# A change to a kernel

A Trainium2 kernel in raw Bass. Each change is traced through the code before it is run; then its result is given, and at the end why.

## The inputs

From the reference program:

~~~python
kernel_name = 'mk_flamingo_gated_d2_seqx_r8_d89b05'
~~~

The reference program's inputs, by name, type and shape:

~~~text
x: float32 [16, 64, 256]
ctx_2048: float32 [16, 64, 256]
mask_BxS2_ik0: int32 [16, 64]
g_xattn: float32 [2]
g_ffn: float32 [2]
L0_xattn_Wq: float32 [256, 256]
L0_xattn_bq: float32 [256]
L0_xattn_Wk: float32 [256, 256]
L0_xattn_bk: float32 [256]
L0_xattn_Wv: float32 [256, 256]
L0_xattn_bv: float32 [256]
L0_xattn_Wo: float32 [256, 256]
L0_xattn_bo: float32 [256]
L0_xattn_ln_gamma: float32 [256]
L0_xattn_ln_beta: float32 [256]
L0_xattn_residual_scale: float32 []
L0_ffn_rw1: float32 [256, 128]
L0_ffn_rw2: float32 [128, 8]
L0_ffn_w1: float32 [8, 256, 1024]
L0_ffn_b1: float32 [8, 1024]
L0_ffn_w2: float32 [8, 1024, 256]
L0_ffn_b2: float32 [8, 256]
L1_ffn_gate_weight: float32 [64, 256]
L1_ffn_inv_mapping: int32 [8, 8]
L1_ffn_mask_up_W: float32 [8, 256, 8]
L1_ffn_gate_W: float32 [8, 176, 256]
L1_ffn_gate_qa: float32 [8, 8, 8, 256]
L1_ffn_gate_qb: float32 [8, 8, 176, 8]
L1_ffn_gate_scale: float32 [8, 176]
L1_ffn_up_W: float32 [8, 176, 256]
L1_ffn_up_qa: float32 [8, 8, 8, 256]
L1_ffn_up_qb: float32 [8, 8, 176, 8]
L1_ffn_up_scale: float32 [8, 176]
L1_ffn_down_W: float32 [8, 256, 176]
L1_ffn_down_qa: float32 [8, 8, 8, 176]
L1_ffn_down_qb: float32 [8, 8, 256, 8]
L1_ffn_down_scale: float32 [8, 256]
L1_ffn_sh_gate_W: float32 [352, 256]
L1_ffn_sh_up_W: float32 [352, 256]
L1_ffn_sh_down_W: float32 [256, 352]
~~~

## The kernel

This version passes the check below. Parts that the changes do not touch are left out, as marked.

~~~python
from contextlib import ExitStack
import concourse.bass as bass
from concourse import mybir
ALU = mybir.AluOpType
ACT = mybir.ActivationFunctionType
AX = mybir.AxisListType
F32 = mybir.dt.float32
F32R = mybir.dt.float32r
I32 = mybir.dt.int32
ds = bass.ds
P = 128
B, S, D = 16, 64, 256
T = B * S
NT = T // P
KT = D // P
NH, HD = 16, 16
HT = P // HD
HP = NH // 2
# ... lines 19 to 25 left out
NSLOT, CAP, ST = 15, 255, 256
NS = 2
KR = K1 * R1
CH = 512
NCH = T // CH
TC = CH // P
# ... lines 32 to 35 left out
CLIP = 50.0
QSCALE = 1.0 / float(HD) ** 0.5
RES_MAX = 0.3
WX, WL, WD, WA, WN = 0, 1024, 1408, 1920, 2176
SD, SN = 3 * P * KT, 3 * P * KT + 2 * D
# ... lines 41 to 43 left out
XC, XR = 4, 2
NR = P // 32
# ... lines 46 to 53 left out
def apart(engine, turns):
    engine.sem_inc(turns, 1)
def each(ap, n):
    p, a = ap.shape
    return ap.unsqueeze(2).broadcast_to([p, a, n])
# ... lines 59 to 61 left out
def build(nc, x_in, ctxT_in, ctxTt_in, ctx2_in, mask_in, gx_in, gf_in, wq_in, wk_in, wv_in, wo_in, bqk_in,
          rows_in, rs_in, rw1_in, rw2_in, w1_in, b1_in, w2_in, b2_in, gw_in, inv_in, mu_in, wf_in, sc_in,
          ws_in, out):
    with ExitStack() as ctx:
        psum = [ctx.enter_context(nc.psum_tensor(f"bank{i}", [P, 512], F32)) for i in range(8)]
        def buf(name, shape, dt=F32, where=ctx):
            return where.enter_context(nc.sbuf_tensor(name, shape, dt))
        def sem(name):
            return ctx.enter_context(nc.semaphore(name))
        x = buf("x", [P, NT, D])
# ... lines 72 to 78 stand in the diff
        var = buf("var", [P, NT])
        mhalf = buf("mhalf", [P, NT])
        raw = buf("raw", [P, 2 * 2048])
        whi = buf("whi", [P, 2, 4096], F32R)
        wlo = buf("wlo", [P, 2, 4096], F32R)
        wts = buf("wts", [P, NT, 2, E0])
# ... lines 85 to 108 left out
        def split_keys(pool, keysT, kx, kx_ready, b, j, mask):
            for k in range(KT):
                keys = keysT[:, k, ds(b * S, S)]
                nc.gpsimd.tensor_tensor(kx[:, j, k, :, :], rows(keys, mask.shape[1]), each(mask, S), ALU.mult
                                        ).then_inc(kx_ready, 1)
        def over_tiles(engine, step, unrolled=False):
            def body(it, last):
                for s in range(XR):
                    after = [(XR * it + s + d, (s + d) % XR) for d in range(3)]
                    step(*(None if last and s + d >= XR else after[d] for d in range(3)))
            if unrolled:
                for it in range(NT // XR - 1):
                    body(it, False)
            else:
                with engine.Fori(0, NT // XR - 1) as it:
                    body(it, False)
            body(NT // XR - 1, True)
        class Norm:
# ... lines 127 to 133 left out
            def statistics(self, dve, v, scale2=None, src=None, before=None, stats_done=False):
                src = x if src is None else src
                for half in range(2):
                    tiles = slice(half * NT // 2, (half + 1) * NT // 2)
# ... lines 138 to 151 left out
            def power(self, pool):
                for half in range(2):
                    tiles = slice(half * NT // 2, (half + 1) * NT // 2)
# ... lines 155 to 157 left out
            def normalise(self, dve, src=None):
                src = x if src is None else src
                for t in range(NT):
                    if t % (NT // 2) == 0:
                        dve.wait_ge(self.rstd_ready, self.halves + t // (NT // 2) + 1)
                    nc.vector.tensor_scalar(self.hn[:, t, :], src[:, t, :], mv[:, t, 0:1], rstd[:, t:t + 1],
                                            ALU.subtract, ALU.mult).then_inc(self.rows_ready, 1)
            def transpose(self, pe):
                for t in range(NT):
                    pe.wait_ge(self.rows_ready, self.tiles + t + 1)
                    for k in range(KT):
                        at = k * 2 * P + (t % 2) * P
                        last = nc.tensor.transpose(psum[t // 2][:, at:at + P], self.hn[:, t, k * P:(k + 1) * P],
# ... lines 171 to 176 left out
        far = buf("far", [P, S], F32, s46)
        lo_b = buf("lo_b", [P, S], F32, s46)
# ... lines 179 to 194 left out
        with ExitStack() as s1:
            def buf1(name, shape, dt=F32):
                return buf(name, shape, dt, s1)
            kT = buf1("kT", [P, KT, T])
            qT = buf1("qT", [P, KT, T])
            oT = buf1("oT", [P, KT, T])
            wo = buf1("wo", [P, KT, D])
            wv = buf1("wv", [P, KT, D])
            lrow = buf1("lrow", [P, 4, D])
# ... lines 204 to 210 stand in the diff
            ld = {n: sem(f"ld_{n}") for n in ("wk", "wqk", "rest", "small", "mask")}
            ld_x, ld_ctx = [sem(f"ld_x{h}") for h in range(2)], [sem(f"ld_ctx{h}") for h in range(2)]
            const_ready, cst_zero = sem("const_ready"), sem("cst_zero")
            act_step = sem("act_step1")
            n1 = Norm(hn, 0, 0)
            k_done, q_done, h_ready = sem("k_done"), sem("q_done"), sem("h_ready")
            with ExitStack() as s1a:
# ... lines 218 to 226 left out
                with nc.Block() as block:
                    @block.sync
                    def _(sp):
# ... lines 230 to 241 left out
                        for h in range(2):
                            sp.dma_start(mraw[h * S:(h + 1) * S, :], mask_in).then_inc(ld["mask"], 16)
# ... lines 244 to 250 left out
                    def _(pool):
# ... lines 252 to 256 left out
                        g(nc.gpsimd.memset(hmask[:, :], 1.0))
# ... lines 258 to 261 left out
                        g(nc.gpsimd.affine_select(out=hmask[:, :], in_=hmask[:, :], compare_op=ALU.is_ge, fill=0.0,
                                                  base=0, pattern=[[-HD, HT]], channel_multiplier=1))
                        g.wait()
                        g(nc.gpsimd.affine_select(out=hmask[:, :], in_=hmask[:, :], compare_op=ALU.is_ge, fill=0.0,
                                                  base=HD - 1, pattern=[[HD, HT]], channel_multiplier=-1))
                        g.wait()
                        g(nc.gpsimd.tensor_tensor(pmask[:, 0:4], hmask[:, 0:4], hmask[:, 4:8], ALU.add))
                        g.wait()
                        g(nc.gpsimd.tensor_tensor(pmask[:, 4:6], pmask[:, 0:2], pmask[:, 2:4], ALU.add))
                        n1.power(pool)
                        nc.gpsimd.memset(vx[:, :, :, :], 0.0).then_inc(vx_zero, 1)
                        for h in range(2):
                            pool.wait_ge(vx_zero, h + 1)
                            nc.gpsimd.memset(vx[h * S:(h + 1) * S, :, :, h * VC + HD:h * VC + HD + 1], 1.0
                                             ).then_inc(vx_zero, 1)
                        pool.wait_ge(vx_zero, 3)
# ... lines 278 to 284 stand in the diff
                        n1.statistics(dve, v, before=lambda half: dve.wait_ge(ld_x[half], 16))
                        dve.wait_ge(ld["mask"], 32)
                        v(nc.vector.tensor_copy(mflt[:, :], mraw[:, :]))
                        v.wait()
                        v(nc.vector.tensor_scalar(mcol[:, 0, :], mflt[:, :], 0.5, None, ALU.is_gt))
                        dve.wait_ge(ld["small"], 48)
                        v(nc.vector.tensor_scalar(rs2[:, 0:1], rsr[:, :], 0.0, RES_MAX, ALU.max, ALU.min))
                        v.wait()
                        v(nc.vector.tensor_scalar(mcol[:, 1, :], mcol[:, 0, :], -1.0, CLIP, ALU.add, ALU.mult))
# ... lines 294 to 318 left out
                    def _(act):
                        a = Steps(act, act_step)
                        for c in range(NCH):
                            cols = slice(c * CH, (c + 1) * CH)
# ... lines 323 to 331 left out
                        for c in range(NCH):
                            for m in range(KT):
                                act.wait_ge(k_done, c * KT + m + 1)
                                a(nc.scalar.activation(kT[:, m, c * CH:(c + 1) * CH], psum[4 + m * NCH + c][:, :],
# ... lines 336 to 339 left out
                        for m in range(KT):
                            for c in range(NCH):
                                act.wait_ge(q_done, m * NCH + c + 1)
                                nc.scalar.activation(qT[:, m, c * CH:(c + 1) * CH], psum[m * NCH + c][:, :],
                                                     ACT.Identity, bias=bqk[:, 0, m:m + 1], scale=QSCALE)
            with ExitStack() as s2:
                cv = buf("cv", [P, XR, KT, P], F32, s2)
                sc = buf("sc", [P, XC, CH], F32, s2)
                pt = buf("pt", [P, XC, CH], F32, s2)
                rc = buf("rc", [P, XR, NH], F32, s2)
                o = buf("o", [P, XR, NH, HD], F32, s2)
                cv_in = [sem(f"cv_in{j}") for j in range(XR)]
                v_done, vx_ready, s_done, sc_ready = sem("v_done"), sem("vx_ready"), sem("s_done"), sem("sc_ready")
                p_ready, pv_done, rc_ready, o_ready = sem("p_ready"), sem("pv_done"), sem("rc_ready"), sem("o_ready")
                o_turned, o_copied = sem("o_turned"), sem("o_copied")
                NI = B // XC
                with nc.Block() as block:
                    @block.sync
                    def _(sp):
                        with sp.Fori(0, NI) as it:
                            for j in range(XR):
                                sp.wait_ge(v_done, XR * it + j + 1)
                                sp.dma_start(cv[:, j, :, :],
                                             ctxTt_in[ds(XR * it + j, 1)].rearrange("o (k p) c -> p (o k) c", p=P)
                                             ).then_inc(cv_in[j], 16)
                    @block.gpsimd
                    def _(pool):
# ... lines 367 to 373 stand in the diff
                        pe.sem_inc(s_done, XC)
                        def values(tile):
                            n, s = tile
                            pe.wait_ge(o_copied, n + 1)
                            pe.wait_ge(cv_in[s], 16 * ((n - s) // XR) + 16 if isinstance(n, int)
                                       else (n - s) * (16 // XR) + 16)
                            for k in range(KT):
                                last = nc.tensor.matmul(psum[s][:, 0:D], cv[:, s, k, :], wv[:, k, :],
                                                        start=(k == 0), stop=(k == KT - 1))
# ... lines 383 to 398 stand in the diff
                            pe.wait_ge(o_ready, n + 1)
                            pe.wait_ge(vx_ready, 2 * (2 * n + 2))
                            pe.wait_ge(p_ready, 2 * n + 2 + XC)
                            for hp in range(HP):
                                for h in range(2):
                                    j = 2 * s + h
                                    last = nc.tensor.matmul(psum[6 + s][h * S:(h + 1) * S, hp * 2 * VC:(hp + 1) * 2 * VC],
                                                            pt[:, j, hp * S:(hp + 1) * S], vx[:, j, hp, :],
                                                            start=True, stop=True)
                                    if hp == HP - 1:
                                        last.then_inc(pv_done, 1)
                        def turn(tile):
                            n, s = tile
                            pe.wait_ge(o_ready, n + 1 + XR)
                            for k in range(KT):
                                last = nc.tensor.transpose(psum[s][:, k * P:(k + 1) * P],
                                                           o[:, s, k * HT:(k + 1) * HT, :].rearrange(
                                                               "p h d -> p (h d)"), ident[:, :])
                            last.then_inc(o_turned, 1)
                        def step(tile, nxt, _):
                            if nxt is not None:
                                scores(nxt)
                            product(tile)
                            if nxt is not None:
                                values(nxt)
                            pe.wait_ge(vx_ready, 4 * (tile[0] + 1))
# ... lines 425 to 434 stand in the diff
                            dve.wait_ge(v_done, n + 1 + XR)
                            dve.wait_ge(pv_done, 2 * n + 2)
                            for g in range(2):
                                bank = psum[s][:, 0:D].rearrange("p (q h d) -> p q h d", h=2, d=HD)
                                own = slice(g * S, (g + 1) * S)
                                for h in range(2):
                                    nc.vector.tensor_tensor(
                                        vx[h * S:(h + 1) * S, 2 * s + g, :, h * VC:h * VC + HD], bank[own, :, h, :],
                                        lrow[own, 0, :].rearrange("p (q h d) -> p q h d", h=2, d=HD)[:, :, h, :],
# ... lines 444 to 453 stand in the diff
                            dve.wait_ge(pv_done, 2 * n + 2 + XC)
                            dve.wait_ge(o_ready, n + 1)
                            heads = psum[6 + s][:, 0:HP * 2 * VC].rearrange("p (h c) -> p h c", c=VC)
                            nc.vector.reciprocal(rc[:, s, :], heads[:, :, HD]).then_inc(rc_ready, 1)
                            dve.wait_ge(rc_ready, n + 1)
                            dve.wait_ge(o_turned, n + 1)
                            nc.vector.tensor_tensor(o[:, s, :, :], heads[:, :, 0:HD], each(rc[:, s, :], HD),
                                                    ALU.mult).then_inc(o_ready, 1)
                        def step(tile, nxt, _):
# ... lines 463 to 469 left out
                        over_tiles(dve, step)
                    @block.scalar
                    def _(act):
                        nc.scalar.preload_act_table(ACT.Exp)
                        act.sem_inc(p_ready, XC)
                        act.sem_inc(pv_done, XC)
                        act.sem_inc(o_turned, XR)
                        act.sem_inc(o_copied, XR)
                        def exponentials(tile):
# ... lines 479 to 485 stand in the diff
                                                     scale=mcol[:, 0, ds(b, 1)]).then_inc(p_ready, 1)
                        def step(tile, nxt, _):
                            if nxt is not None:
                                exponentials(nxt)
                            n, s = tile
                            act.wait_ge(o_turned, n + 1 + XR)
                            apart(act, turns)
                            nc.scalar.activation(oT[:, :, ds(n * P, P)],
# ... lines 494 to 496 left out
                        over_tiles(act, step)
            with ExitStack() as s3:
# ... lines 499 to 509 left out
                with nc.Block() as block:
# ... lines 511 to 515 left out
                    def _(pool):
# ... lines 517 to 528 left out
                        for n, part in enumerate((order[:, 0:E0, :], order[:, E0:, :])):
                            nc.gpsimd.affine_select(out=part, in_=part, compare_op=ALU.is_ge, fill=0.0, base=n - 1,
# ... lines 531 to 557 left out
                    def _(dve):
# ... lines 559 to 570 left out
                        for t in range(NT):
                            v(nc.vector.scalar_tensor_tensor(dl[:, t, :], dl[:, t, :], mv[:, t, 0:1], gm[:, 0, :],
                                                             ALU.subtract, ALU.mult))
# ... lines 574 to 584 left out
                    def _(act):
                        for j in range(4):
                            cols = slice(2 * P * j, 2 * P * (j + 1))
# ... lines 588 to 597 left out
        with ExitStack() as s4:
# ... lines 599 to 608 left out
            W1, W2 = slice(0, 2048), slice(2048, 4096)
# ... lines 610 to 621 left out
            with nc.Block() as block:
                @block.sync
                def _(sp):
# ... lines 625 to 631 left out
                    for i in range(NSLOT):
# ... lines 633 to 636 left out
                        sp.dma_start(raw1[s].rearrange("p (k i) -> p k i", k=KT),
                                     w1_in[ds(e, 1)].rearrange("o (k p) i -> p (o k) i", p=P)
# ... lines 639 to 641 left out
                        sp.dma_start(raw2[s].rearrange("p (c d) -> p c d", c=C0),
                                     w2_in[ds(e, 1)].rearrange("o (c p) d -> p (o c) d", p=P)
# ... lines 644 to 646 left out
                        sp.dma_start(b1s[:, i % 4, :], b1_in[:, ds(e * C0, C0)]).then_inc(b1_sem[i % 4], 16)
# ... lines 648 to 657 left out
                def _(pool):
                    for n, part in enumerate((xhi, xlo)):
                        nc.gpsimd.memset(part[:, :, :, ST - 1:ST].bitcast(F32), 0.0).then_inc(col_zero, 1)
# ... lines 661 to 664 left out
                    for h in range(2):
                        for bound, fill in ((far, -FAR), (lo_b, MASKED)):
                            part = bound[h * S:(h + 1) * S, :]
                            g(nc.gpsimd.affine_select(out=part, in_=part, compare_op=ALU.is_ge, fill=fill, base=0,
                                                      pattern=[[-1, S]], channel_multiplier=1))
# ... lines 670 to 677 left out
                def _(pe):
# ... lines 679 to 688 left out
                    def turn(i):
# ... lines 690 to 693 left out
                        for t in range(2):
                            for k in range(KT):
                                at = k * ST + t * P
                                last = nc.tensor.transpose(turn_bank(i)[:, at:at + P], xs[:, s, t, k * P:(k + 1) * P],
                                                           ident[:, :])
                        last.then_inc(x_turned, 1)
                    def hidden(i):
# ... lines 701 to 705 left out
                        for m in range(C0):
# ... lines 707 to 710 left out
                            for k in range(KT):
                                at = k * I0 + m * P
                                for w, a in ((wlo, xhi), (whi, xlo), (whi, xhi)):
                                    last = nc.tensor.matmul(psum[b][:, half:half + ST], w[:, s, at:at + P],
# ... lines 715 to 718 left out
                    def output(i):
# ... lines 720 to 723 left out
                        for t in range(2):
                            n = 0
                            for m in range(C0):
                                if t == 0 and m % 2 == 0:
                                    pe.wait_ge(split_ready, 4 * i + m // 2 + 1)
                                at = 2048 + m * D
                                for h, w in ((hlo, whi), (hhi, wlo), (hhi, whi)):
                                    last = nc.tensor.matmul(y_bank(i)[:, t * D:(t + 1) * D],
                                                            h[:, s, m, t * P:(t + 1) * P], w[:, s, at:at + D],
# ... lines 733 to 744 left out
                def _(act):
# ... lines 746 to 761 left out
                    def gelu(i):
# ... lines 763 to 766 left out
                        for b in range(4):
# ... lines 768 to 770 left out
                            for half in range(2):
                                m, cols = 2 * b + half, slice(half * ST, (half + 1) * ST)
# ... lines 773 to 794 left out
                def _(dve):
                    v = dve_steps
                    def choose():
                        logits = psum[6][:, 0:NT * E0].rearrange("p (t e) -> p t e", e=E0)
                        v(nc.vector.tensor_reduce(t1[:, 0, :], logits, AX.X, ALU.max))
                        v.wait()
                        nc.vector.tensor_tensor(lg[:, :, :], logits, each(t1[:, 0, :], E0), ALU.subtract
# ... lines 802 to 804 left out
                        for k in range(2):
                            v(nc.vector.tensor_reduce(t1[:, 3 + k, :], lg[:, :, :], AX.X, ALU.max))
                            if k == 0:
                                v(nc.vector.tensor_reduce(t1[:, 1, :], lg[:, :, :], AX.X, ALU.add))
                            v.wait()
                            v(nc.vector.tensor_tensor(t8[:, 0, :, :], lg[:, :, :], each(t1[:, 3 + k, :], E0),
# ... lines 811 to 814 left out
                            v(nc.vector.tensor_reduce(t1[:, 5, :], t8[:, 1, :, :], AX.X, ALU.max))
                            v.wait()
                            v(nc.vector.tensor_tensor(oh[:, k, :, :], t8[:, 1, :, :], each(t1[:, 5, :], E0),
# ... lines 818 to 823 left out
                    def position():
                        v(nc.vector.tensor_tensor(runs[:, 0, 4:, :], oh[:, 0, :, :], oh[:, 1, :, :], ALU.add))
                        v.wait()
                        for n, back in enumerate((1, 2, 4)):
                            step = nc.vector.tensor_tensor(runs[:, n + 1, 4:, :], runs[:, n, 4:, :],
                                                           runs[:, n, 4 - back:4 + NT - back, :], ALU.add)
                            v(step) if n < 2 else step.then_inc(runs_ready, 1)
                            v.wait()
                        for k in range(2):
                            nc.vector.tensor_reduce(cnt[:, k, :], oh[:, k, :, :].rearrange("p t e -> p e t"), AX.X,
# ... lines 834 to 837 left out
                        v(nc.vector.tensor_tensor(full[:, :, :], each(total, 5), rows(steps[:, :], E0), ALU.is_gt))
                        v.wait()
                        v(nc.vector.tensor_reduce(fill[:, :], full[:, :, :], AX.X, ALU.add))
# ... lines 841 to 843 left out
                        v(nc.vector.tensor_reduce(place[:, :], span[:, :, :], AX.X, ALU.add))
                        v.wait()
                        v(nc.vector.tensor_tensor(t8[:, 2, :, :], rank, rows(place[:, 0:E0], NT), ALU.add))
                        v(nc.vector.tensor_tensor(under[:, :, :], rows(place[:, E0:2 * E0 - 1], NSLOT),
                                                  each(places[:, :], E0 - 1), ALU.is_le))
# ... lines 849 to 851 left out
                        v(nc.vector.tensor_reduce(whose[:, :], under[:, :, :], AX.X, ALU.add))
                        v.wait()
                        nc.vector.tensor_copy(expert[:, :], whose[:, :]).then_inc(routing_ready, 1)
                        v(nc.vector.tensor_reduce(posf[:, :], sel[:, :, :, :].rearrange("p k t e -> p (k t) e"), AX.X,
# ... lines 856 to 859 left out
                    def weigh():
# ... lines 861 to 868 left out
                        v(nc.vector.tensor_reduce(first[0:E0, 2, 0:1], first[0:E0, 1, :], AX.X, ALU.add))
# ... lines 870 to 875 left out
                        for k in range(2):
                            w = each(t1[:, 6 + k, :], E0)
                            v(nc.vector.tensor_tensor(t8[:, 2 * k, :, :], oh[:, k, :, :], w, ALU.mult))
                            v(nc.vector.tensor_tensor(t8[:, 2 * k + 1, :, :], rows(actv[:, k, :], NT), oh[:, k, :, :],
                                                      ALU.subtract))
# ... lines 881 to 885 left out
                    def w1_split(i):
# ... lines 887 to 892 left out
                        nc.vector.tensor_tensor(wlo[:, s, W1], raw1[s], whi[:, s, W1].bitcast(F32), ALU.subtract
                                                ).then_inc(w1_low, 1)
                    def w2_lo(i):
                        s = i % 2
                        dve.wait_ge(w2_high, i + 1)
                        nc.vector.tensor_tensor(wlo[:, s, W2], raw2[s], whi[:, s, W2].bitcast(F32), ALU.subtract
                                                ).then_inc(w2_low, 1)
                    def x_lo(i):
                        s = i % 2
                        dve.wait_ge(xhi_ready, i + 1)
                        nc.vector.tensor_tensor(xlo[:, s, :, 0:CAP], turn_bank(i)[:, :].rearrange(
                            "p (k t) -> p k t", k=KT)[:, :, 0:CAP], xhi[:, s, :, 0:CAP].bitcast(F32), ALU.subtract
                            ).then_inc(xlo_ready, 1)
                    def split(i):
                        s = i % 2
                        for b in range(4):
                            dve.wait_ge(hi_ready, 4 * i + b + 1)
                            part = slice(2 * b, 2 * b + 2)
                            nc.vector.tensor_tensor(hlo[:, s, part, :].rearrange("p m t -> p (m t)"), ga[:, b, :],
                                                    hhi[:, s, part, :].rearrange("p m t -> p (m t)").bitcast(F32),
                                                    ALU.subtract).then_inc(split_ready, 1)
# ... lines 914 to 927 left out
        with ExitStack() as s5:
            hn = buf("hn5", [P, NT, D], F32, s5)
            ctxT = buf("ctxT5", [P, KT, T], F32, s5)
            qT = buf("qT5", [P, KT, T], F32, s5)
# ... lines 932 to 934 left out
            far_r = buf("far_r", [P, S], F32R, s5)
            ident_r = buf("ident_r", [P, P], F32R, s5)
            kx = buf("kx6", [P, XC, KT, 2, S], F32, s5)
            kx_ready = sem("kx6_ready")
# ... lines 939 to 943 left out
            with nc.Block() as block:
# ... lines 945 to 953 left out
                def _(pool):
# ... lines 955 to 966 left out
                    for j in range(2):
                        split_keys(pool, ctxT, kx, kx_ready, j, j, pmask[:, 4:6])
# ... lines 969 to 1005 left out
                def _(act):
# ... lines 1007 to 1012 left out
                    for j in range(4):
                        nc.scalar.activation(qT[:, :, 2 * P * j:2 * P * (j + 1)], n5.turned_bank(act, j), ACT.Copy,
# ... lines 1015 to 1020 left out
            with ExitStack() as s6:
                cv = buf("cv6", [P, XC, D], F32, s6)
                vx = buf("vx6", [P, XC, HP, 2 * VC], F32, s6)
                sm = buf("sm6", [P, XR, KT, HT, S], F32, s6)
                mx = buf("mx6", [P, XR, KT, HT], F32, s6)
                pt = buf("pt6", [P, XR, HP, P], F32, s6)
                rc = buf("rc6", [P, XR, NH], F32, s6)
                o = buf("o6", [P, XR, NH, HD], F32, s6)
                cv_in = [sem(f"cv6_in{j}") for j in range(XC)]
                vx_zero, mx_ready, vx_ready = sem("vx6_zero"), sem("mx6_ready"), sem("vx6_ready")
                s_done, s_read, e_ready = sem("s6_done"), sem("s6_read"), sem("e6_ready")
                p_turned, pt_ready, pv_done, o_added = sem("p6_turned"), sem("pt6_ready"), sem("pv6_done"), sem("o6_added")
                sub_ready, out_step = sem("sub6_ready"), sem("out_step")
                NI = B // XC
                with nc.Block() as block:
                    @block.sync
                    def _(sp):
                        with sp.Fori(0, NI) as it:
                            for j in range(XC):
                                sp.wait_ge(vx_ready, 2 * (XC * it + j + 1))
                                src = ctx2_in[ds(XC * it + j, 1)].rearrange("o s d -> (o s) d")
                                for h in range(2):
                                    sp.dma_start(cv[h * S:(h + 1) * S, j, :], src).then_inc(cv_in[j], 16)
                    @block.gpsimd
                    def _(pool):
                        for j in range(2, XC):
# ... lines 1047 to 1057 stand in the diff
                                    split_keys(pool, ctxT, kx, kx_ready, 2 * (n + XR) + h, 2 * s + h, pmask[:, 4:6])
                        for h in range(NS):
                            pool.wait_ge(wsh_ready, h + 1)
                            nc.gpsimd.tensor_tensor(wlo[:, h, WN:WN + SN], raw[:, h * SN:(h + 1) * SN],
                                                    whi[:, h, WN:WN + SN].bitcast(F32), ALU.subtract
                                                    ).then_inc(ws_ready, 1)
                    @block.tensor
                    def _(pe):
                        pe.sem_inc(s_done, XC)
                        pe.sem_inc(pv_done, XC)
                        def scores(tile):
                            n, s = tile
                            pe.wait_ge(kx_ready, KT * (2 * n + 2))
                            pe.wait_ge(s_read, NR * (n + 1))
                            for r in range(NR):
                                nc.tensor.matmul(psum[r][:, 0:2 * KT * S], ident_r[:, :], rows(far_r[:, :], 2 * KT),
                                                 start=True, stop=False)
                            for k in range(KT):
                                for h in range(2):
                                    own = slice(h * S, (h + 1) * S)
                                    for r in range(NR):
                                        dims = slice(32 * r, 32 * r + 32)
                                        last = nc.tensor.matmul(psum[r][own, 2 * k * S:2 * (k + 1) * S],
                                                                qT[dims, k, (2 * n + h) * S:(2 * n + h + 1) * S],
                                                                kx[dims, 2 * s + h, k, :, :].rearrange(
                                                                    "p h s -> p (h s)"), start=False, stop=(k == KT - 1))
                            last.then_inc(s_done, 2)
                        def step(tile, nxt, _):
# ... lines 1086 to 1088 left out
                            for k in range(KT):
                                pe.wait_ge(e_ready, KT * n + k + 1 + KT * XR)
                                pe.wait_ge(pt_ready, KT * n + k + 1)
                                for q in range(HP // KT):
                                    last = nc.tensor.transpose(psum[4 + k][:, q * P:(q + 1) * P],
                                                               sm[:, s, k, 2 * q:2 * q + 2, :].rearrange(
# ... lines 1095 to 1098 left out
                            pe.wait_ge(vx_ready, 2 * (2 * n + 2) + 2 * XC)
                            for hp in range(HP):
                                for h in range(2):
                                    last = nc.tensor.matmul(
                                        psum[6 + s][h * S:(h + 1) * S, hp * 2 * VC:(hp + 1) * 2 * VC],
                                        pt[:, s, hp, h * S:(h + 1) * S], vx[:, 2 * s + h, hp, :],
                                        start=True, stop=True)
                                    if hp == HP - 1:
                                        last.then_inc(pv_done, 1)
                        scores((0, 0))
                        over_tiles(pe, step, unrolled=True)
                    @block.vector
                    def _(dve):
                        dve.sem_inc(s_read, NR)
                        dve.sem_inc(o_added, XR)
# ... lines 1114 to 1116 left out
                        for h in range(2):
                            v(nc.vector.memset(vx[h * S:(h + 1) * S, :, :, h * VC + HD:h * VC + HD + 1], 1.0))
                        def masked(tile):
                            n, s = tile
                            dve.wait_ge(p_turned, KT * (n + 1))
                            dve.wait_ge(s_done, 2 * n + 2 + XC)
                            for r in range(NR):
                                part = sm[:, s, :, 2 * r:2 * r + 2, :]
                                nc.vector.tensor_tensor(
                                    part, psum[r][:, 0:2 * KT * S].rearrange("p (k h s) -> p k h s", k=KT, h=2),
# ... lines 1127 to 1135 stand in the diff
                            n, s = tile
                            v = Steps(dve, out_step, n * 2)
                            dve.wait_ge(pv_done, 2 * n + 2 + XC)
                            dve.wait_ge(o_added, n + XR)
                            heads = psum[6 + s][:, 0:HP * 2 * VC].rearrange("p (h c) -> p h c", c=VC)
                            v(nc.vector.reciprocal(rc[:, s, :], heads[:, :, HD]))
                            v.wait()
                            v(nc.vector.tensor_tensor(o[:, s, :, :], heads[:, :, 0:HD], each(rc[:, s, :], HD),
                                                      ALU.mult))
                            v.wait()
                            rows_x = x[:, ds(n, 1), :].rearrange("p o d -> p (o d)")
# ... lines 1147 to 1149 left out
                        over_tiles(dve, step)
                    @block.scalar
                    def _(act):
                        act.sem_inc(e_ready, KT * XR)
                        act.sem_inc(pt_ready, KT)
                        act.sem_inc(p_turned, KT * XR)
                        act.sem_inc(vx_ready, 2 * XC)
                        def values(tile):
                            n, s = tile
                            for g in range(2):
                                j = 2 * s + g
                                act.wait_ge(cv_in[j], 32 * ((n - s) // XR) + 32 if isinstance(n, int)
                                            else (n - s) * (32 // XR) + 32)
                                act.wait_ge(pv_done, 2 * n + g + 1)
                                for h in range(2):
                                    r = slice(h * S, (h + 1) * S)
# ... lines 1166 to 1169 left out
                        def exponentials(tile):
                            n, s = tile
                            for k in range(KT):
                                act.wait_ge(sub_ready, KT * n + k + 1)
                                part = sm[:, s, k, :, :]
                                nc.scalar.activation(part, part, ACT.Exp).then_inc(e_ready, 1)
                        def step(tile, nxt, after):
                            n, s = tile
                            for k in range(KT):
                                act.wait_ge(p_turned, KT * n + k + 1 + KT * XR)
# ... lines 1180 to 1192 left out
                        over_tiles(act, step)
        s46.close()
        with ExitStack() as s7:
# ... lines 1196 to 1212 left out
            def load_group(sp, g):
                sp.dma_start(raw[:, 0:WN], wf_in[ds(g, 1)].rearrange("o p c -> (o p) c")).then_inc(w_loaded, 16)
                for h in range(2):
                    sp.dma_start(scb[h * S:(h + 1) * S, :], sc_in[ds(g, 1), h, :].broadcast_to([S, NSC])
                                 ).then_inc(w_loaded, 16)
                sp.dma_start(mur[:, :], mu_in[ds(g, 1)].rearrange("o r d -> (o r) d")
                             ).then_inc(w_loaded, 16)
            def scale(pool, g):
# ... lines 1221 to 1224 left out
                dn = raw[S:P, WD + D:WD + 2 * D]
                nc.gpsimd.tensor_tensor(dn, dn, scb[S:P, 3 * P:NSC], ALU.mult).then_inc(scaled_ready, 1)
                pool.wait_ge(scaled_ready, g + 1)
            def stack_mixing(pool, g, s):
# ... lines 1229 to 1232 left out
                g_(nc.gpsimd.tensor_tensor(mul_[:, 0, :], mur[:, :], muh[:, :].bitcast(F32), ALU.subtract))
# ... lines 1234 to 1241 left out
            def low_part(pool, g, s, part):
                a, b = WPARTS[part]
                pool.wait_ge(wh_ready, 2 * g + part + 1)
                to = prep_ready if part == 1 else prep_step
                nc.gpsimd.tensor_tensor(wlo[:, s, a:b], raw[:, a:b], whi[:, s, a:b].bitcast(F32), ALU.subtract
                                        ).then_inc(to, 1)
            def high_part(s, part):
                a, b = WPARTS[part]
                nc.scalar.activation(whi[:, s, a:b], raw[:, a:b], ACT.Copy).then_inc(wh_ready, 1)
            with ExitStack() as s7a:
# ... lines 1252 to 1277 left out
                with nc.Block() as block:
# ... lines 1279 to 1284 left out
                    def _(pool):
# ... lines 1286 to 1295 left out
                        pool.sem_inc(iota_ready, 1)
# ... lines 1297 to 1309 left out
                    def _(dve):
# ... lines 1311 to 1334 left out
                        for k in range(KT):
                            dve.wait_ge(nhi_ready, k + 1)
                            nc.vector.tensor_tensor(nlo[:, k, :], hT[:, k, :], nhi[:, k, :].bitcast(F32),
                                                    ALU.subtract).then_inc(nlo_ready, 1)
# ... lines 1339 to 1357 left out
                with nc.Block() as block:
# ... lines 1359 to 1363 left out
                    def _(pool):
                        scale(pool, 0)
                        stack_mixing(pool, 0, 0)
                        for part in range(2):
                            low_part(pool, 0, 0, part)
# ... lines 1369 to 1371 left out
                    def _(pe):
# ... lines 1373 to 1376 left out
                        def hidden(q):
# ... lines 1378 to 1381 left out
                            cols = slice(c * CH, (c + 1) * CH)
                            for j in range(3):
                                ops = []
                                for k in range(KT):
                                    at = WN + (k * 3 + j) * P
                                    ops += [(w[:, h, at:at + P], a[:, k, cols])
                                            for w, a in ((wlo, nhi), (whi, nlo), (whi, nhi))]
                                product(psum[4 + j][:, :], 3 * KT, ops).then_inc(s_t, 1)
                        def down(q):
                            h = q // NCH
                            pe.wait_ge(s_lo, 2 * q + 2)
                            for t in range(TC):
                                if q:
                                    pe.wait_ge(s_acc, TC * (q - 1) + t + 1)
                                tok = slice(t * P, (t + 1) * P)
                                ops = []
                                for m, r in enumerate(UNITS):
                                    at = WN + SD + m * D
                                    ops += [(a[0:r, q % 2, m, tok], w[0:r, h, at:at + D])
                                            for a, w in ((hlo, whi), (hhi, wlo), (hhi, whi))]
                                product(psum[S_BANKS[t]][:, 0:D], 6, ops).then_inc(s_dn, 1)
                        def by_place(c):
# ... lines 1404 to 1409 left out
                            for t in range(TC):
                                at = (c * TC + t) * P
                                last = nc.tensor.matmul(psum[7 * c][:, t * E1:(t + 1) * E1],
                                                        wdT[:, at:at + P], sel[:, :], start=True, stop=True)
# ... lines 1414 to 1435 left out
                    def _(dve):
                        v = v7
                        def split(q):
# ... lines 1439 to 1448 left out
                            for m, r in enumerate(UNITS):
                                dve.wait_ge(s_hi, 2 * q + m + 1)
                                nc.vector.tensor_tensor(hlo[0:r, q % 2, m, :], hf[0:r, m, :],
                                                        hhi[0:r, q % 2, m, :].bitcast(F32), ALU.subtract
# ... lines 1453 to 1463 left out
                        halves = [slice(c * TC, (c + 1) * TC) for c in range(NCH)]
                        for h in halves:
                            v(nc.vector.tensor_reduce(t1[:, 0, h], logits[:, h, :], AX.X, ALU.max))
                            v.wait()
                            nc.vector.tensor_tensor(pr[:, h, :], logits[:, h, :], each(t1[:, 0, h], E1), ALU.subtract
                                                    ).then_inc(lm_ready, 1)
                        for c, h in enumerate(halves):
                            dve.wait_ge(ex_ready, c + 1)
                            v(nc.vector.tensor_reduce(t1[:, 1, h], pr[:, h, :], AX.X, ALU.add))
# ... lines 1473 to 1475 left out
                            v(nc.vector.tensor_tensor(pr[:, h, :], pr[:, h, :], each(t1[:, 2, h], E1), ALU.mult))
# ... lines 1477 to 1490 left out
                        for c, h in enumerate(halves):
# ... lines 1492 to 1496 left out
                            v(nc.vector.tensor_reduce(tg8[:, 0, h, :], f3, AX.X, ALU.add))
# ... lines 1498 to 1502 left out
                            v(nc.vector.tensor_reduce(tg8[:, 1, h, :], z3, AX.X, ALU.max))
                            v.wait()
                            nc.vector.tensor_tensor(zg, zg, each(tg8[:, 1, h, :].rearrange("p t g -> p (t g)"), K1),
                                                    ALU.subtract).then_inc(z_ready, 1)
                        split(1)
                        accumulate(0)
                        for c, h in enumerate(halves):
                            flat, z, f3, z3, zg = views(h)
                            dve.wait_ge(ez_ready, c + 1)
                            v(nc.vector.tensor_reduce(tg8[:, 2, h, :], z3, AX.X, ALU.add))
# ... lines 1513 to 1515 left out
                            v(nc.vector.tensor_tensor(zg, zg, each(tg8[:, 0, h, :].rearrange("p t g -> p (t g)"), K1),
# ... lines 1517 to 1520 left out
                            nc.vector.tensor_tensor(wst[:, h, :, 2 * K1:3 * K1], z3,
                                                    wst[:, h, :, 0:K1].bitcast(F32), ALU.subtract
# ... lines 1523 to 1533 left out
                    def _(act):
# ... lines 1535 to 1546 left out
                        halves = [slice(c * TC, (c + 1) * TC) for c in range(NCH)]
# ... lines 1548 to 1577 left out
            with ExitStack() as s8:
# ... lines 1579 to 1605 left out
                def pair(it, first=False, last=False):
                    seq = [item_of(2 * it + s, s, c) for s in range(2) for c in range(NCH)]
                    before = None if first else item_of(2 * it - 1, 1, NCH - 1)
                    after = None if last else item_of(2 * it + 2, 0, 0)
                    return list(zip([before] + seq[:-1], seq, seq[1:] + [after]))
                def over_items(engine, body):
                    for p, i, n in pair(0, first=True):
# ... lines 1613 to 1621 left out
                with nc.Block() as block:
# ... lines 1623 to 1649 left out
                    def _(pe):
# ... lines 1651 to 1672 left out
                        def body(prev, i, nxt):
# ... lines 1674 to 1706 left out
                            if i is not None:
                                wait(pe, "walo_ready", n + 1)
                                for f, (w, a) in enumerate(((wlo, wahi), (whi, walo), (whi, wahi))):
                                    for j in range(2):
                                        r, at = slice(j * KR, (j + 1) * KR), WL + j * P
# ... lines 1712 to 1735 left out
                    def _(dve):
                        def mix(i):
# ... lines 1738 to 1744 left out
                            for k in range(KT):
                                wait(dve, "xhi_ready", KT * n + k + 1)
                                nc.vector.tensor_tensor(xlo[:, i["c"], k, :], xef[:, k, :], xhi[:, i["c"], k, :].bitcast(F32),
                                                        ALU.subtract).then_inc(q8["xlo_ready"], 1)
# ... lines 1749 to 1758 left out
                        def body(prev, i, nxt):
# ... lines 1760 to 1796 left out
                            if i is not None:
                                wait(dve, "hhi_ready", 2 * n + 1)
                                nc.vector.tensor_tensor(h0lo[:, c, :], h0f, h0hi[:, c, :].bitcast(F32),
                                                        ALU.subtract).then_inc(q8["hlo_ready"], 1)
# ... lines 1801 to 1933 left out
~~~

## The check

Each version is built for the chip and then run in the instruction-level simulator with its race detector on. The run must end, and the outputs must be finite and agree with the reference within bounds. A version can fail by a data race, a semaphore race, a deadlock, NaN or inf, wrong values, a read of memory that it has not written, or a refusal by the build. The simulator fills memory that was never written with NaN and refuses most reads of bytes that still belong to an earlier tile.

## Change 1, to the kernel above

~~~diff
--- before.py
+++ after.py
@@ -72,7 +72,6 @@
         ident = buf("ident", [P, P])
         hmask = buf("hmask", [P, HT])
         tg = buf("tg", [P, 4])
-        pmask = buf("pmask", [P, 6])
         stats = buf("stats", [P, NT, 6])
         mv = buf("mv", [P, NT, 2])
         rstd = buf("rstd", [P, NT])
@@ -204,7 +203,8 @@
             mcol = buf1("mcol", [P, 2, B])
             rs2 = buf1("rs2", [P, 2])
             zrow = buf1("zrow", [P, D])
-            kx = buf1("kx", [P, XC, KT, HT, S])
+            kx = buf1("kx", [P, XC, KT, 2, S])
+            pmask = buf1("pmask", [P, 6])
             kx_ready = sem("kx_ready")
             vx = buf1("vx", [P, XC, HP, 2 * VC])
             vx_zero = sem("vx_zero")
@@ -278,7 +278,7 @@
                         g.wait()
                         pool.wait_ge(act_step, 2 + KT)
                         for j in range(XC):
-                            split_keys(pool, kT, kx, kx_ready, j, j, hmask[:, :])
+                            split_keys(pool, kT, kx, kx_ready, j, j, pmask[:, 4:6])
                     @block.vector
                     def _(dve):
                         v = dve_steps
@@ -367,7 +367,7 @@
                         with pool.Fori(1, NI) as it:
                             for j in range(XC):
                                 pool.wait_ge(s_done, XC * it + j + 1)
-                                split_keys(pool, kT, kx, kx_ready, XC * it + j, j, hmask[:, :])
+                                split_keys(pool, kT, kx, kx_ready, XC * it + j, j, pmask[:, 4:6])
                     @block.tensor
                     def _(pe):
                         pe.sem_inc(v_done, XR)
@@ -383,16 +383,17 @@
                             last.then_inc(v_done, 1)
                         def scores(tile):
                             n, s = tile
+                            pe.wait_ge(sc_ready, NR * n + NR * XR)
                             for h in range(2):
                                 j = 2 * s + h
                                 pe.wait_ge(kx_ready, KT * (2 * n + h + 1))
-                                pe.wait_ge(sc_ready, 2 * n + h + 1)
-                                for hp in range(HP):
-                                    k, q = hp // (HP // KT), 2 * (hp % (HP // KT))
-                                    last = nc.tensor.matmul(psum[2 + j][:, hp * S:(hp + 1) * S],
-                                                            kx[:, j, k, q:q + 2, :],
-                                                            qT[:, k, ds((2 * n + h) * S, S)],
-                                                            start=True, stop=True)
+                                for k in range(KT):
+                                    at = (h * KT + k) * S
+                                    for r in range(NR):
+                                        own = slice(32 * r, 32 * r + 32)
+                                        last = nc.tensor.matmul(psum[2 + r][:, at:at + S], kx[own, j, k, :, :],
+                                                                qT[own, k, ds((2 * n + h) * S, S)],
+                                                                start=True, stop=True)
                                 last.then_inc(s_done, 1)
                         def product(tile):
                             n, s = tile
@@ -425,10 +426,10 @@
                             turn(tile)
                         scores((0, 0))
                         values((0, 0))
-                        over_tiles(pe, step)
+                        over_tiles(pe, step, unrolled=True)
                     @block.vector
                     def _(dve):
-                        dve.sem_inc(sc_ready, XC)
+                        dve.sem_inc(sc_ready, NR * XR)
                         dve.sem_inc(o_ready, XR)
                         def values(tile):
                             n, s = tile
@@ -444,10 +445,13 @@
                                         ALU.add).then_inc(vx_ready, 1)
                         def clip(tile):
                             n, s = tile
-                            for h in range(2):
-                                dve.wait_ge(s_done, 2 * n + h + 1 + XC)
-                                dve.wait_ge(p_ready, 2 * n + h + 1)
-                                nc.vector.tensor_scalar(sc[:, 2 * s + h, :], psum[2 + 2 * s + h][:, :], CLIP, -CLIP,
+                            dve.wait_ge(s_done, 2 * n + 2 + XC)
+                            dve.wait_ge(p_ready, 2 * n + 2)
+                            pair = sc[:, 2 * s:2 * s + 2, :].rearrange("p j (k r q) -> p j k r q", k=KT, r=NR)
+                            for r in range(NR):
+                                part = psum[2 + r][:, 0:2 * KT * S]
+                                nc.vector.tensor_scalar(pair[:, :, :, r, :],
+                                                        part.rearrange("p (j k q) -> p j k q", j=2, k=KT), CLIP, -CLIP,
                                                         ALU.min, ALU.max).then_inc(sc_ready, 1)
                         def divide(tile):
                             n, s = tile
@@ -479,7 +483,7 @@
                             n, s = tile
                             for h in range(2):
                                 b, j = 2 * n + h, 2 * s + h
-                                act.wait_ge(sc_ready, b + 1 + XC)
+                                act.wait_ge(sc_ready, NR * (n + 1) + NR * XR)
                                 act.wait_ge(pv_done, b + 1)
                                 apart(act, turns)
                                 nc.scalar.activation(pt[:, j, :], sc[:, j, :], ACT.Exp, bias=mcol[:, 1, ds(b, 1)],
@@ -1047,11 +1051,6 @@
                             split_keys(pool, ctxT, kx, kx_ready, j, j, pmask[:, 4:6])
                         for n in range(NT):
                             s = n % XR
-                            for k in range(KT):
-                                part = sm[:, s, k, :, :]
-                                pool.wait_ge(mx_ready, n + 1)
-                                nc.gpsimd.tensor_tensor(part, part, each(mx[:, s, k, :], S), ALU.subtract
-                                                        ).then_inc(sub_ready, 1)
                             if n + XR < NT:
                                 pool.wait_ge(s_done, 2 * n + 2 + XC)
                                 for h in range(2):
@@ -1127,9 +1126,13 @@
                                     lo_b[:, :].unsqueeze(1).unsqueeze(1).broadcast_to([P, KT, 2, S]), ALU.max
                                     ).then_inc(s_read, 1)
                             dve.wait_ge(s_read, NR * (n + 2))
-                            nc.vector.tensor_reduce(mx[:, s, :, :].rearrange("p k h -> p (k h)"),
-                                                    sm[:, s, :, :, :].rearrange("p k h s -> p (k h) s"), AX.X, ALU.max
-                                                    ).then_inc(mx_ready, 1)
+                            for k in range(KT):
+                                nc.vector.tensor_reduce(mx[:, s, k, :], sm[:, s, k, :, :], AX.X, ALU.max
+                                                        ).then_inc(mx_ready, 1)
+                            for k in range(KT):
+                                dve.wait_ge(mx_ready, KT * n + k + 1)
+                                nc.vector.tensor_tensor(sm[:, s, k, :, :], sm[:, s, k, :, :], each(mx[:, s, k, :], S),
+                                                        ALU.subtract).then_inc(sub_ready, 1)
                         def step(tile, nxt, _):
                             if nxt is not None:
                                 masked(nxt)
~~~

### Trace

1. The diff, hunk by hunk.
 - The `pmask` buffer leaves the outer `ctx` scope.
 - `kx` of the first attention shrinks from HT = 8 head rows to 2. `pmask` becomes `buf1("pmask", [P, 6])` in scope `s1`.
 - The two `split_keys(pool, kT, ...)` calls take `pmask[:, 4:6]` instead of `hmask`.
 - PE `scores` now uses 32-partition slices, banks 2 to 5 by `r`, and a new `sc_ready` wait.
 - The PE loop is unrolled, and the seed of `sc_ready` becomes NR * XR.
 - `clip` waits for both halves and makes four `tensor_scalar` calls into a rearranged `sc`.
 - `exponentials` gets a new `sc_ready` threshold.
 - In the last attention the Pool subtraction goes. DVE does one reduce and one subtraction per `k`, with `mx_ready` and `sub_ready`.

2. Mask content. `pmask[:, 0:4]` is `hmask[:, 0:4]` + `hmask[:, 4:8]`, and `pmask[:, 4:6]` adds its column pairs. Column 4 therefore holds heads 0, 2, 4, 6 and column 5 the odd ones. Inside a 32-partition slice `r` there are two heads, 2r and 2r+1, so the mask splits them by parity. The old operand was `kx[:, j, k, q:q + 2, :]` with q = 2r. The new slice contracts 32 rows instead of 128, and the dropped rows were zeros. The products agree.

3. Is the first block's mask complete before Pool reads it? The write of `pmask[:, 4:6]` goes through `g(...)`. The context line `g.wait()` stands directly before `pool.wait_ge(act_step, 2 + KT)` and the calls. That closes it for the first use.

4. Layout of scores. A matmul writes `psum[2 + r][:, at:at + S]` with at = (2h + k) * 64, so the columns used are 0 to 255, inside one 2 KiB bank. Bank r holds (j, k, q). The destination `pair` splits 512 as (k, r, q), so a column is k*256 + r*64 + q, which is hp*64 + q with hp = 4k + r. The old hp had k = hp // 4 and q = 2 * (hp % 4). The two layouts match. Each row tile has its own bank, which meets the Trainium skill's PSUM page: different row tiles are not able to access the same PSUM bank at the same time. Each group is a single matmul with start, so clearing bits harms no partial sum.

5. Counts on `sc_ready`. The seed is 4 * 2 = 8 and each clip adds 4. `scores(n)` waits for 4n + 8: tile 0 passes on the seed, tile 1 needs 12 (clip 0), tile 7 needs 36 (clip 6). So the banks are free before they are overwritten. `exponentials(n)` waits for 4(n+1) + 8, which is clip n complete. `clip(n)` waits for `s_done` at 2n + 2 + 4, both halves of tile n, and for `p_ready` at 2n + 2. With seed 4 that means exponentials through tile n-2, the last readers of that half of `sc`. All of these close.

6. Could the tighter `scores` wait make a cycle? PE in step n issues `scores(n+1)`, which needs clip n. Clip n needs scores n from PE step n-1 and exponentials n-2. Those exponentials need `pv_done` at b+1, met by products up to tile n-4 with the seed of 4. None of this needs PE step n. The DVE `step` body is left out, so its internal order is not shown; the printed waits give no cycle.

7. `kx` reuse. Pool waits for `s_done` at 4*it + j + 1 with seed 4, so scores of batch 4(it-1) + j. The increment sits on the last matmul of that batch. The TensorE page states that matmuls complete in program order, row tiles included, so this closes. Unrolling makes n an integer; `values` has the matching integer branch, 16 * ((n - s) // XR) + 16. It gives 16, 16, 32, 32 and so on to 64.

8. Operands of `clip`: both sides are [128, 2, 2, 64], a PSUM fp32 read and an SBUF fp32 write on VectorE. That is legal by the PSUM page. The `kx` shape [P, 4, 2, 2, 64] matches `each(mask, S)` with two columns.

9. Last attention. Tile n reduces twice, bringing `mx_ready` to 2n + 2. The subtraction for k waits for 2n + k + 1: tile 0 waits for 1 and 2, tile 3 for 7 and 8, tile 7 for 15 and 16. The semaphore wait gives the same-engine read after write that the VectorE page requires. `sub_ready` still rises by 2 per tile, and ACT waits for 2n + k + 1. Overwriting `sm` and `mx` at tile n+2 waits for `p_turned` at 2(n+3) = 2n + 6, which with seed 4 includes tile n's transposes. Those follow `e_ready` and so the subtractions. This closes. Pool keeps its `s_done` wait before refilling.

10. Who else reads `pmask`? Two places remain outside `s1`. In the `s5` block stands `split_keys(pool, ctxT, kx, kx_ready, j, j, pmask[:, 4:6])`. In the `s6` block the same operand appears for j from 2 and in the n loop. The old allocation was in `ctx` and lived to the end. The new one is `buf1`, so it enters `s1`, and `with ExitStack() as s1` closes before `with ExitStack() as s4` at the same indentation. The Python name still resolves, but its bytes have been returned.

11. Does anything keep those bytes intact? The printed `s1` buffers before `pmask` take per partition: kT, qT, oT 8 KiB each; wo and wv 2 KiB each; lrow 4 KiB; zrow 1 KiB; kx 4 KiB. That is at least 37 KiB into the released region. Scope `s4` then puts expert buffers such as `xs`, `xhi`, `xlo`, `hhi`, `hlo` and `ga` there. `hhi` and `hlo` hold [P, 2, 8, 256] fp32-sized data, 16 KiB each if shaped as their indexing suggests. The span across the `pmask` bytes is very likely rewritten, though the `s4` allocations are left out. No printed line rewrites `pmask` after `s1`; its only printed writes are in the first block.

12. What is met first? The first late reads are Pool's two calls in the `s5` block. They multiply `ctxT` by bytes that hold an expert-stage tensor's data. Later, cv6 (4 KiB), vx6 and sm6 lie on top of roughly 29 KiB of printed `s5` buffers, so the address can also fall in vx6 or sm6 while DVE or ACT writes them. That would be a race, but it follows the `s5` reads and depends on unseen sizes. If the stale read were tolerated, the masks would be arbitrary and the final scores wrong.

13. Weighing. The attention rewrite in both places closes on every count. The shortened lifetime of `pmask` does not: its readers in `s5` and `s6` are certain on every schedule. The forecast is a refused read of bytes holding another tensor's data. A race in `s6` and wrong values are the weaker alternatives.

Verdict before the run: it reads memory that it has not written, or goes out of bounds (chance of passing: 4 in 100).

### Result

The version read memory that it had not written, or went out of bounds.

~~~text
RuntimeError: Attempt to read data for sbuf tensor pmask (id: 58) accessed memory that's potentially conflicting with
  - ga (line 68, 
~~~

## Trying a fix

Step 10 found this fault. The message names `pmask` and `ga`, one of the expert buffers that step 11 expected over the released bytes; it is cut after line 68, the line inside `buf`. The repair has to keep `pmask` allocated through `s5` and `s6`, so the buffer returns to `ctx`.

~~~diff
--- before.py
+++ after.py
@@ -73,4 +73,5 @@
         hmask = buf("hmask", [P, HT])
         tg = buf("tg", [P, 4])
+        pmask = buf("pmask", [P, 6])
         stats = buf("stats", [P, NT, 6])
         mv = buf("mv", [P, NT, 2])
@@ -205,5 +206,4 @@
             zrow = buf1("zrow", [P, D])
             kx = buf1("kx", [P, XC, KT, 2, S])
-            pmask = buf1("pmask", [P, 6])
             kx_ready = sem("kx_ready")
             vx = buf1("vx", [P, XC, HP, 2 * VC])
~~~

With `pmask` in `ctx`, no later scope can take its bytes, and the reads in `s5` and `s6` find the mask written in the first block. The outer scope regains only the 24 bytes per partition, before padding, that it held in the passing version, and `kx` stays smaller, so space should suffice. The remaining risk is a fault in the rewritten attentions that the refused read hid; their printed counts close, but the first attention's DVE `step` body is left out. Chance of passing: 85 in 100.

The patched version passed the check.

The run confirms the lifetime fault and, for the simulator, the two rewritten attentions as they stand together; no hunk was tested alone, and the patched version was not run on a chip. The patch cures the fault and adds no order. It gives up one part of the change, the `s1` scope of `pmask`, so its bytes stay taken to the end. The forecast's "space should suffice" rested on left-out allocations; the build bore it out.

## Why change 1 failed

The deciding rule is that an SBUF buffer owns its bytes only until the `ExitStack` it was entered on closes, while its Python name lives on; the simulator refuses most reads of bytes that another tensor has since written. The lifetime comes from the code's nesting, the refusal from the check's statement and the message. Before the change, `pmask` stood in `ctx`, which outlives every reader.

A chip would be harmed as well (not run): expert-stage data would stand where the mask was, `split_keys` would multiply `ctxT` by it into `kx`, and the last attention's scores would be wrong.

The trace in hindsight. Step 10 decided it, by pairing the `buf1` allocation with the readers in `s5` and `s6`; step 12 placed the first read in `s5`, and the message does not name the instruction. The sum of 37 KiB in step 11 holds (24 + 4 + 4 + 1 + 4), as do 4n + 8 on `sc_ready` and 2n + k + 1 on `mx_ready`.

Step 11 rested on the left-out `s4` allocations; the message settles that doubt, since it names one of the buffers listed there. Step 6 left the order inside the DVE `step` body open. The patched version passed, which settles that and the rewritten attentions for the simulator. The possible overlap with `vx6` or `sm6` in step 12 is absent from the patched version, where `pmask` keeps its own bytes.

To carry over. When a change moves a buffer's allocation into an inner `ExitStack`, search for every later use of its name, helper arguments included, and check that each stands before that stack closes; the Python name outlives the bytes.
